# Carrying the score and softmax pipeline across the batch loop's back edge with a constant lead, and re-timing the projection and output pieces

A Trainium2 kernel in raw Bass, reviewed for correctness before it was run.

## The reference

~~~python
import numpy as np
import jax
import jax.numpy as jnp
def _softmax(x, axis=-1):
    return jax.nn.softmax(x, axis=axis)
def _gelu(x):
    return jax.nn.gelu(x, approximate=True)
def _silu(x):
    return jax.nn.silu(x)
def _sigmoid(x):
    return jax.nn.sigmoid(x)
def _layernorm(x, axis=-1, eps=1e-05):
    m = jnp.mean(x, axis=axis, keepdims=True)
    v = jnp.var(x, axis=axis, keepdims=True)
    return (x - m) / jnp.sqrt(v + eps)
def _scatter_add(tgt, idx, src, axis=0):
    return tgt.at[idx].add(src)
def _segment_sum(src, seg, n):
    return jax.ops.segment_sum(src, seg, n)
kernel_name = 'mk_adj_preln_d1_adj_r2_a94aad'
def setup_inputs(seed: int=0):
    np.random.seed(seed)
    _w = jnp.asarray
    def _rec_inputs():
        import jax
        import jax.numpy as jnp
        _gk = jax.random.key(seed)
        x = 7.22e-05 + 1 * jax.random.normal(jax.random.fold_in(_gk, 1), (8, 1024, 512), jnp.float32)
        _a = jax.random.bernoulli(jax.random.fold_in(_gk, 2), 0.015625, (8, 1024, 1024))
        _a = jnp.logical_or(_a, jnp.swapaxes(_a, -1, -2))
        _a = jnp.logical_or(_a, jnp.eye(1024, dtype=bool))
        _af = _a.astype(jnp.float32)
        _af = _af * jax.random.uniform(jax.random.fold_in(_gk, 3), (8, 1024, 1024), jnp.float32, 0.05, 4.42607)
        adj = _af
        return (x, adj)
    x, adj = _rec_inputs()
    def _L0_gnn_setup():
        import jax, jax.numpy as jnp
        import numpy as np
        NUM_HEADS = 16
        key = jax.random.key(seed)
        ks = jax.random.split(key, 7)
        B, N, D = (16, 256, 512)
        return {'x': jax.random.normal(ks[0], (B, N, D), dtype=jnp.float32), 'spatial_encoding': jax.random.normal(ks[1], (B, N, N), dtype=jnp.float32), 'edge_encoding': jax.random.normal(ks[2], (B, N, N), dtype=jnp.float32), 'Wq': jax.random.normal(ks[3], (D, D), dtype=jnp.float32) * D ** (-0.5), 'Wk': jax.random.normal(ks[4], (D, D), dtype=jnp.float32) * D ** (-0.5), 'Wv': jax.random.normal(ks[5], (D, D), dtype=jnp.float32) * D ** (-0.5), 'Wo': jax.random.normal(ks[6], (D, D), dtype=jnp.float32) * D ** (-0.5)}
    _L0_gnn_all = _L0_gnn_setup()
    _L0_gnn_in = {k: v for k, v in _L0_gnn_all.items() if k in ('Wq', 'Wk', 'Wv', 'Wo')}
    del _L0_gnn_all
    return {'x': x, 'adj': adj, 'L0_gnn_Wq': _L0_gnn_in['Wq'], 'L0_gnn_Wk': _L0_gnn_in['Wk'], 'L0_gnn_Wv': _L0_gnn_in['Wv'], 'L0_gnn_Wo': _L0_gnn_in['Wo']}
def reference(x, adj, L0_gnn_Wq, L0_gnn_Wk, L0_gnn_Wv, L0_gnn_Wo):
    import jax
    import jax.numpy as jnp
    def _L0_gnn_ref(x, spatial_encoding, edge_encoding, Wq, Wk, Wv, Wo):
        import jax, jax.numpy as jnp
        import numpy as np
        NUM_HEADS = 16
        B, N, D = x.shape
        H = NUM_HEADS
        hd = D // H
        scale = D ** (-0.5)
        def split_heads(t):
            return t.reshape(B, N, H, hd).transpose(0, 2, 1, 3)
        q = split_heads(x @ Wq.T)
        k = split_heads(x @ Wk.T)
        v = split_heads(x @ Wv.T)
        bias = (spatial_encoding + edge_encoding)[:, None]
        a = jnp.einsum('bhnd,bhmd->bhnm', q, k) * scale + bias
        row_nonzero = jnp.any(a != 0, axis=-1, keepdims=True)
        a = jnp.where(row_nonzero, a, -jnp.inf)
        p = jax.nn.softmax(a, axis=-1)
        p = jnp.where(jnp.isnan(p), 0.0, p)
        o = jnp.einsum('bhnm,bhmd->bhnd', p, v)
        o = o.transpose(0, 2, 1, 3).reshape(B, N, D)
        return o @ Wo.T
    h = jnp.maximum(_layernorm(x, axis=-1), 0.0)
    x = x + _L0_gnn_ref(h, adj, adj, L0_gnn_Wq, L0_gnn_Wk, L0_gnn_Wv, L0_gnn_Wo)
    return x
_drawn_inputs = setup_inputs
def setup_inputs(seed=0):
    import zlib
    import numpy as np
    out = dict(_drawn_inputs(seed))
    spreads = {}
    factors = {'L0_gnn_Wq': 3.331, 'L0_gnn_Wk': 3.282}
    for name, (base, spread) in spreads.items():
        noise = np.random.default_rng([zlib.crc32(name.encode()), seed]).standard_normal(out[name].shape)
        drawn = base * np.exp(spread * noise) if base else spread * noise
        out[name] = jnp.asarray(drawn.astype(out[name].dtype))
    for name, factor in factors.items():
        out[name] = (out[name] * factor).astype(out[name].dtype)
    return out
~~~

## The kernel before

This version passed the check below.

~~~python
from contextlib import ExitStack
import numpy as np
import concourse.bass as bass
from concourse import mybir
ALU = mybir.AluOpType
ACT = mybir.ActivationFunctionType
AX = mybir.AxisListType
F32 = mybir.dt.float32
F32R = mybir.dt.float32r
I32 = mybir.dt.int32
P = 128
B, N, D, HEADS = 8, 1024, 512, 16
HD = D // HEADS
HPG = P // HD
G = HEADS // HPG
NT = N // P
MC = N // P
DC = D // P
HALF = N // 2
UPG = NT * HPG
U = G * UPG
PAIR = 2 * HPG
NP = U // PAIR
LEAF = 64
EPS = 1e-5
NEWTON = 3
RSQRT_BITS = float(0x5F3759DF)
QSCALE = float(D) ** -0.5 / 2.0
HI, LO = 0, 1
PRODUCTS = ((HI, HI), (HI, LO), (LO, HI))
PROJECT = ((2, "k", 0), (5, "k", 1), (18, "q", 0), (21, "q", 1),
           (23, "v", 0), (25, "vt", 0), (27, "v", 1), (29, "vt", 1))
SIDE = [(g * UPG + s, kind, g + 1, i) for g in range(G - 1) for s, kind, i in PROJECT]
LAST = (G - 1) * UPG
SIDE += [(LAST + 2 * t, "ln", G, t) for t in range(NT)]
SIDE += [(LAST + s, kind, G, i) for s, kind, i in (
    (15, "out", 0), (17, "k", 0), (18, "out", 1), (19, "k", 1), (21, "q", 0), (23, "q", 1),
    (25, "out", 2), (26, "out", 3), (30, "out", 4), (31, "out", 5))]
SIDE += [(U, kind, G, i) for kind, i in (
    ("v", 0), ("vt", 0), ("v", 1), ("vt", 1), ("out", 6), ("out", 7))]
SIDE += [(PAIR * (n + 1), "r", 0, n) for n in range(NP)]
SIDE.sort(key=lambda s: (s[0], s[1] != "r"))
FIRST = [(0, "ln", 0, t) for t in range(NT)] + [(0, kind, 0, i) for _, kind, i in PROJECT]
SPLIT = ("k", "q", "ln")
N_SIDE, N_FIRST = len(SIDE), len(FIRST)
N_SPLIT = sum(s[1] in SPLIT for s in SIDE)
N_FIRST_SPLIT = sum(s[1] in SPLIT for s in FIRST)
STACKS = 4 * HPG
def at_slot(slot):
    for n, (at, kind, g, i) in enumerate(SIDE):
        if at == slot:
            yield n, sum(t[1] in SPLIT for t in SIDE[:n]), kind, g, i
def first_pieces():
    for n, (_, kind, g, i) in enumerate(FIRST):
        yield n, sum(t[1] in SPLIT for t in FIRST[:n]), kind, g, i
def number(kind, g, i):
    return next(n for n, s in enumerate(SIDE) if s[1:] == (kind, g, i))
def unit(u):
    g, s = divmod(u, UPG)
    return g, s // HPG, s % HPG
WEIGHTS = ("k", "q", "v")
def weight_load(kind, g):
    return len(WEIGHTS) * g + WEIGHTS.index(kind)
def adj_attention_block(nc, x, adj, wq, wk, wv, wo, y):
    with ExitStack() as ctx:
        def sb(name, shape, dt=F32):
            return ctx.enter_context(nc.sbuf_tensor(name, shape, dt))
        def sem(name):
            return ctx.enter_context(nc.semaphore(name))
        w_split = nc.dram_tensor("w_split", [3, G, P, 2 * DC * P], F32, kind="Internal").ap()
        o_split = nc.dram_tensor("o_split", [2, G, P, N], F32, kind="Internal").ap()
        ident = sb("ident", [P, P])
        hT = [sb("hT_hi", [P, DC, N], F32R), sb("hT_lo", [P, DC, N], F32R)]
        w_proj = sb("w_proj", [P, 2, 2, DC, P], F32R)
        w_out = sb("w_out", [P, 2, DC, D], F32R)
        qf = sb("qf", [P, 2, HALF], F32R)
        kf = sb("kf", [P, 2, HALF], F32R)
        vTh = sb("vTh", [P, HALF])
        q_stack = sb("q_stack", [P, HPG, N], F32R)
        k_stack = sb("k_stack", [P, 2, HPG, N], F32R)
        v_sb = sb("v_sb", [P, 2, MC, P])
        adj_sb = sb("adj_sb", [P, 2, N])
        neg_a = sb("neg_a", [P, 2, N])
        prob = sb("prob", [P, 2, N])
        probT = sb("probT", [P, HPG, MC, 2 * P])
        x_ln = sb("x_ln", [P, 2, D])
        x_res = sb("x_res", [P, 2, D])
        o_norm = sb("o_norm", [P, 2 * P])
        recT = sb("recT", [P, 2 * P])
        o_hl = sb("o_hl", [P, 2, 2 * P], F32R)
        o_in = sb("o_in", [P, 2, 2, G, P], F32R)
        tree = sb("tree", [P, 512 + 256 + 128])
        leaf = sb("leaf", [P, 2, PAIR, LEAF])
        neg_max = sb("neg_max", [P, 2, PAIR])
        neg_sum = sb("neg_sum", [P, PAIR])
        nonzero = sb("nonzero", [P, PAIR])
        rec_sum = sb("rec_sum", [P, PAIR])
        rec = sb("rec", [P, PAIR])
        row_sum = sb("row_sum", [P, 2, PAIR])
        rec_rep = sb("rec_rep", [P, 2, HPG, HD])
        bn = sb("bn", [P, 6])
        mean_var = sb("mean_var", [P, 2])
        var_eps, rstd, newton = sb("var_eps", [P, 1]), sb("rstd", [P, 1]), sb("newton", [P, 1])
        ps = ctx.enter_context(nc.psum_tensor("ps", [P, 8, HALF], F32))
        side = ps[:, 7, :]
        heads_out = ps[:, 6, 0:2 * P]
        s_apart = sem("waits_carried_apart")
        s_zero, s_ident = sem("ident_zeroed"), sem("ident_ready")
        s_wload = [sem(f"weights_loaded_{i}") for i in range(4)]
        s_wt, s_whi, s_wlo = sem("weights_turned"), sem("weights_hi"), sem("weights_lo")
        s_wst = sem("weights_stored")
        s_adj = [sem("adj_loaded_0"), sem("adj_loaded_1")]
        s_x = [sem("x_ln_loaded_0"), sem("x_ln_loaded_1")]
        s_xr = [sem("x_res_loaded_0"), sem("x_res_loaded_1")]
        s_wp = [sem("w_proj_loaded_0"), sem("w_proj_loaded_1")]
        s_oin = [sem("o_in_loaded_0"), sem("o_in_loaded_1")]
        s_kst = sem("k_stacked")
        s_qst = [sem("q_stacked_0"), sem("q_stacked_1")]
        s_qk, s_max, s_exp = sem("scores_ready"), sem("max_ready"), sem("probs_ready")
        s_tree1, s_leaf = sem("scores_read_by_gpsimd"), sem("leaf_ready")
        s_tree = sem("tree_step")
        s_turn = sem("probs_turned")
        s_copy = [sem("first_half_copied"), sem("second_half_copied")]
        s_rr, s_rstep = sem("rec_rep_ready"), sem("rec_step")
        s_pv = sem("heads_ready")
        s_norm, s_ohi, s_olo = sem("o_norm_ready"), sem("o_hi_ready"), sem("o_lo_ready")
        s_ost = sem("o_stored")
        s_piece, s_hi, s_evac = sem("piece_ready"), sem("piece_hi"), sem("piece_evacuated")
        s_bn, s_mv, s_ve, s_guess = sem("bn_ready"), sem("mean_var_ready"), sem("var_eps_ready"), sem("rstd_guessed")
        s_newton, s_xn = sem("newton_step"), sem("xn_ready")
        s_y = [sem("y_stored_0"), sem("y_stored_1")]
        w_dram = (wk, wq, wv, wo)
        w_stage = [hT[0][:].rearrange("p c (h e) -> p (c h) e", h=2), hT[1][:].rearrange("p c (h e) -> p (c h) e", h=2),
                   k_stack[:, 0].rearrange("p c (h e) -> p (c h) e", h=2), w_out[:].rearrange("p s c e -> p (s c) e")]
        w_raw = probT[:].rearrange("p h c n -> p (h c n)").rearrange("p (w o d) -> p w o d", w=4, o=DC)
        block = ctx.enter_context(nc.Block())
        def pieces_before(b):
            return 0 if b is None else N_FIRST + b * N_SIDE
        def splits_before(b):
            return 0 if b is None else N_FIRST_SPLIT + b * N_SPLIT
        def groups_before(b):
            return 0 if b is None else b * G
        def norms_before(b):
            return 0 if b is None else NT + b * NT
        def apart(eng):
            eng.sem_inc(s_apart, 1)
        @block.sync
        def _(sp):
            def load_weights(load):
                g, which = divmod(load, len(WEIGHTS))
                sp.dma_start(w_proj[:, load % 2].rearrange("p s c e -> p (s c e)").bitcast(F32),
                             w_split[which, g % G]).then_inc(s_wp[load % 2], 16)
            def stack(kind, g, half):
                cols = slice(half * HALF, (half + 1) * HALF)
                for h in range(HPG):
                    dims = slice(h * HD, (h + 1) * HD)
                    for r in range(4):
                        rows = slice(r * HD, (r + 1) * HD)
                        if kind == "k":
                            sp.dma_start(k_stack[rows, g % 2, h, cols].bitcast(F32),
                                         kf[dims, r % 2, :].bitcast(F32)).then_inc(s_kst, 16)
                        else:
                            sp.dma_start(q_stack[rows, h, cols].bitcast(F32),
                                         qf[dims, r // 2, :].bitcast(F32)).then_inc(s_qst[half], 16)
            def load_x(b, t):
                sp.dma_start(x_ln[:, t % 2, :], x[b, t * P:(t + 1) * P, :]).then_inc(s_x[t % 2], 16)
            def load_adj(b, t):
                sp.dma_start(adj_sb[:, t % 2, :], adj[b, t * P:(t + 1) * P, :]).then_inc(s_adj[t % 2], 16)
            def store_heads(b, n):
                cols = slice((n % 4) * 2 * P, (n % 4 + 1) * 2 * P)
                sp.wait_ge(s_ohi, b * NP + n + 1)
                apart(sp)
                sp.wait_ge(s_olo, b * NP + n + 1)
                apart(sp)
                sp.dma_start(o_split[:, n // 4, :, cols].rearrange("s p n -> p s n"),
                             o_hl[:].bitcast(F32)).then_inc(s_ost, 16)
            def load_out_inputs(b, t):
                rows = slice(t * P, (t + 1) * P)
                if t >= 2:
                    sp.wait_ge(s_y[t % 2], 16 * (b * (NT // 2) + t // 2))
                    apart(sp)
                sp.dma_start(x_res[:, t % 2, :], x[b, rows, :]).then_inc(s_xr[t % 2], 16)
                sp.wait_ge(s_ost, 16 * (b * NP + (G - 1) * 4 + t // 2 + 1))
                apart(sp)
                for part in (HI, LO):
                    sp.dma_start(o_in[:, t % 2, part].bitcast(F32), o_split[part, :, :, rows].rearrange("g p n -> p g n")
                                 ).then_inc(s_oin[t % 2], 16)
            def after_piece(b, xb, n, kind, g, i):
                done = pieces_before(b) + n + 1
                if kind == "ln" and i + 2 < NT:
                    sp.wait_ge(s_piece, done)
                    apart(sp)
                    load_x(xb, i + 2)
                if kind == "k" or (kind == "q" and (i == 0 or b is None)):
                    if b is not None and kind == "q":
                        sp.wait_ge(s_qk, b * U + (g - 1) * UPG + UPG // 2)
                        apart(sp)
                    sp.wait_ge(s_evac, done)
                    apart(sp)
                    stack(kind, g, i)
                if kind in WEIGHTS and i == 1:
                    sp.wait_ge(s_piece, done)
                    apart(sp)
                    load_weights(weight_load(kind, g) + 2)
                if kind == "out":
                    sp.wait_ge(s_evac, done)
                    apart(sp)
                    sp.dma_start(y[b, i * P:(i + 1) * P, :], x_res[:, i % 2, :]).then_inc(s_y[i % 2], 16)
            for i, w in enumerate(w_dram):
                sp.dma_start(w_raw[:, i], w.rearrange("(o p) d -> p o d", p=P)).then_inc(s_wload[i], 16)
            load_x(0, 0)
            load_x(0, 1)
            load_adj(0, 0)
            for i in range(len(WEIGHTS)):
                sp.wait_ge(s_whi, DC * (i + 1))
                sp.wait_ge(s_wlo, DC * (i + 1))
                for g in range(G):
                    sp.dma_start(w_split[i, g].rearrange("p (s e) -> p s e", e=P),
                                 w_stage[i][:, :, g * P:(g + 1) * P].bitcast(F32)).then_inc(s_wst, 16)
            sp.wait_ge(s_wst, 16 * len(WEIGHTS) * G)
            load_weights(0)
            load_weights(1)
            for n, _, kind, g, i in first_pieces():
                after_piece(None, 0, n, kind, g, i)
            with sp.Fori(0, B) as b:
                nb = (b + 1) % B
                for u in range(U):
                    g, s = divmod(u, UPG)
                    if s % HPG == 0:
                        t = u // HPG + 1
                        if u:
                            sp.wait_ge(s_max, b * U + u)
                            apart(sp)
                        load_adj(b if t < NT * G else nb, t % NT)
                    if u > 0:
                        for n, _, kind, pg, i in at_slot(u - 1):
                            after_piece(b, nb, n, kind, pg, i)
                    if s == UPG - 1:
                        sp.wait_ge(s_qk, b * U + (g + 1) * UPG)
                        apart(sp)
                        sp.wait_ge(s_evac, pieces_before(b) + number("q", g + 1, 1) + 1)
                        apart(sp)
                        stack("q", g + 1, 1)
                    if u >= PAIR + 3 and (u - 3) % PAIR == 0:
                        store_heads(b, (u - 3) // PAIR - 1)
                    if u in (LAST - 4, LAST - 3):
                        load_x(nb, u - LAST + 4)
                    for t, at in ((0, 12), (1, 12), (2, 20), (3, 21), (4, 28), (5, 29)):
                        if u == LAST + at:
                            load_out_inputs(b, t)
                for n, _, kind, pg, i in at_slot(U - 1):
                    after_piece(b, nb, n, kind, pg, i)
                store_heads(b, NP - 1)
                load_out_inputs(b, NT - 2)
                load_out_inputs(b, NT - 1)
                for n, _, kind, pg, i in at_slot(U):
                    after_piece(b, nb, n, kind, pg, i)
                for i in range(2):
                    sp.wait_ge(s_y[i], 16 * (b * (NT // 2) + NT // 2))
                    apart(sp)
            for i in range(2):
                sp.wait_ge(s_y[i], 16 * B * NT // 2)
                apart(sp)
                sp.wait_ge(s_wp[i], 16 * (B * G * len(WEIGHTS) // 2 + (3 if i == 0 else 2)))
                apart(sp)
            sp.wait_ge(s_adj[0], 16 * (B * G * NT // 2 + 1))
            apart(sp)
        @block.gpsimd
        def _(pool):
            def rstd_of(k):
                pool.wait_ge(s_guess, k + 1)
                for step in range(NEWTON):
                    done = (k * NEWTON + step) * 4
                    pool.tensor_tensor(newton[:], rstd[:], rstd[:], ALU.mult).then_inc(s_newton, 1)
                    pool.wait_ge(s_newton, done + 1)
                    pool.tensor_tensor(newton[:], newton[:], var_eps[:], ALU.mult).then_inc(s_newton, 1)
                    pool.wait_ge(s_newton, done + 2)
                    apart(pool)
                    pool.tensor_scalar(newton[:], newton[:], -0.5, 1.5, ALU.mult, ALU.add).then_inc(s_newton, 1)
                    pool.wait_ge(s_newton, done + 3)
                    pool.tensor_tensor(rstd[:], rstd[:], newton[:], ALU.mult).then_inc(s_newton, 1)
                    if step + 1 < NEWTON:
                        pool.wait_ge(s_newton, done + 4)
            pool.memset(ident[:], 0.0).then_inc(s_zero, 1)
            pool.wait_ge(s_zero, 1)
            pool.affine_select(out=ident[:], in_=ident[:], compare_op=ALU.not_equal, fill=1.0, base=0,
                               pattern=[[-1, P]], channel_multiplier=1).then_inc(s_ident, 1)
            for t in range(NT):
                rstd_of(t)
            with pool.Fori(0, B) as b:
                for u in range(U):
                    n = u // PAIR
                    done = b * U + u
                    pool.wait_ge(s_max, done + 1)
                    pool.tensor_tensor(tree[:, 0:512], neg_a[:, u % 2, 0:512], neg_a[:, u % 2, 512:1024],
                                       ALU.add).then_inc(s_tree1, 1)
                    pool.wait_ge(s_tree1, done + 1)
                    pool.tensor_tensor(tree[:, 512:768], tree[:, 0:256], tree[:, 256:512],
                                       ALU.add).then_inc(s_tree, 1)
                    pool.wait_ge(s_tree, done * 2 + 1)
                    pool.tensor_tensor(tree[:, 768:896], tree[:, 512:640], tree[:, 640:768],
                                       ALU.add).then_inc(s_tree, 1)
                    pool.wait_ge(s_tree, done * 2 + 2)
                    pool.tensor_tensor(leaf[:, n % 2, u % PAIR, :], tree[:, 768:832], tree[:, 832:896],
                                       ALU.add).then_inc(s_leaf, 1)
                    if u >= LAST - 1 and (u - LAST) % 2 and (u - LAST + 1) // 2 < NT:
                        rstd_of(norms_before(b) + (u - LAST + 1) // 2)
        @block.tensor
        def _(pe):
            def scores(b, u):
                g, t, h = unit(u)
                if u >= 2:
                    pe.wait_ge(s_max, b * U + u - 1)
                if u % UPG == 0:
                    pe.wait_ge(s_kst, 16 * 2 * STACKS * (b * G + g + 1))
                    pe.wait_ge(s_qst[0], 16 * STACKS * (b * G + g + 1))
                if u % UPG == UPG // 2:
                    pe.wait_ge(s_qst[1], 16 * STACKS * (b * G + g + 1))
                for half in range(2):
                    mm = pe.matmul(ps[:, 2 * (u % 2) + half, :], q_stack[:, h, t * P:(t + 1) * P],
                                   k_stack[:, g % 2, h, half * HALF:(half + 1) * HALF], start=True, stop=True)
                mm.then_inc(s_qk, 1)
            def turn_probs(b, u):
                pe.wait_ge(s_exp, b * U + u + 1)
                for half in range(2):
                    if u:
                        pe.wait_ge(s_copy[half], b * U + u)
                    for c in range(4):
                        mm = pe.transpose(ps[:, 4 + half, c * P:(c + 1) * P],
                                          prob[:, u % 2, (4 * half + c) * P:(4 * half + c + 1) * P], ident[:])
                    mm.then_inc(s_turn, 1)
            def times_v(b, n):
                g = n // 4
                if n:
                    pe.wait_ge(s_norm, b * NP + n)
                pe.wait_ge(s_copy[0], b * U + PAIR * (n + 1))
                pe.wait_ge(s_copy[1], b * U + PAIR * (n + 1))
                pe.wait_ge(s_evac, pieces_before(b) + (number("vt", g, 1) + 1 if g else 0))
                for c in range(MC):
                    for h in range(HPG):
                        mm = pe.matmul(ps[h * HD:(h + 1) * HD, 6, 0:2 * P], v_sb[:, g % 2, c, h * HD:(h + 1) * HD],
                                       probT[:, h, c, :], start=(c == 0), stop=(c == MC - 1))
                mm.then_inc(s_pv, 1)
            def piece(b, n, kind, g, i):
                if n or b is not None:
                    pe.wait_ge(s_evac, pieces_before(b) + n)
                if kind in WEIGHTS:
                    load = weight_load(kind, g)
                    if i == 0:
                        loads = 0 if b is None else b * (G * len(WEIGHTS) // 2)
                        pe.wait_ge(s_wp[load % 2], 16 * (loads + load // 2 + 1))
                    for k, (c, (pw, ph)) in enumerate((c, p) for c in range(DC) for p in PRODUCTS):
                        mm = pe.matmul(side, w_proj[:, load % 2, pw, c, :], hT[ph][:, c, i * HALF:(i + 1) * HALF],
                                       start=(k == 0), stop=(k == DC * len(PRODUCTS) - 1))
                elif kind == "vt":
                    for c in range(4):
                        mm = pe.transpose(side[:, c * P:(c + 1) * P], vTh[:, c * P:(c + 1) * P], ident[:])
                elif kind == "ln":
                    pe.wait_ge(s_xn, norms_before(b) + i + 1)
                    for c in range(DC):
                        mm = pe.transpose(side[:, c * P:(c + 1) * P], x_ln[:, i % 2, c * P:(c + 1) * P], ident[:])
                elif kind == "r":
                    pe.wait_ge(s_rr, b * NP + i + 1)
                    for j in range(2):
                        mm = pe.transpose(side[:, j * P:(j + 1) * P],
                                          rec_rep[:, j].rearrange("p h d -> p (h d)"), ident[:])
                else:
                    pe.wait_ge(s_oin[i % 2], 32 * (b * (NT // 2) + i // 2 + 1))
                    for k, (c, (po, pw)) in enumerate((c, p) for c in range(G) for p in PRODUCTS):
                        mm = pe.matmul(side, o_in[:, i % 2, po, c, :], w_out[:, pw, c, :],
                                       start=(k == 0), stop=(k == G * len(PRODUCTS) - 1))
                mm.then_inc(s_piece, 1)
            pe.wait_ge(s_ident, 1)
            for k in range(4 * DC):
                w, ic = divmod(k, DC)
                if ic == 0:
                    pe.wait_ge(s_wload[w], 16)
                if k >= 4:
                    pe.wait_ge(s_wlo, k - 3)
                for oc in range(DC):
                    mm = pe.transpose(ps[:, k % 4, oc * P:(oc + 1) * P],
                                      w_raw[:, w, oc, ic * P:(ic + 1) * P], ident[:])
                mm.then_inc(s_wt, 1)
            pe.wait_ge(s_wlo, 4 * DC)
            for n, _, kind, g, i in first_pieces():
                piece(None, n, kind, g, i)
            with pe.Fori(0, B) as b:
                scores(b, 0)
                scores(b, 1)
                for u in range(U):
                    if u + 2 < U:
                        scores(b, u + 2)
                    turn_probs(b, u)
                    if u and u % PAIR == 0:
                        times_v(b, u // PAIR - 1)
                    for n, _, kind, g, i in at_slot(u):
                        piece(b, n, kind, g, i)
                times_v(b, NP - 1)
                for n, _, kind, g, i in at_slot(U):
                    piece(b, n, kind, g, i)
        @block.scalar
        def _(act):
            def probs(b, u):
                n = u // PAIR
                act.wait_ge(s_max, b * U + u + 1)
                if u >= 2:
                    act.wait_ge(s_turn, (b * U + u - 1) * 2)
                act.activation(prob[:, u % 2, :], neg_a[:, u % 2, :], ACT.Exp,
                               bias=neg_max[:, n % 2, u % PAIR:u % PAIR + 1], scale=-1.0,
                               accum_out=row_sum[:, n % 2, u % PAIR:u % PAIR + 1]).then_inc(s_exp, 1)
            def copy_turned(b, u):
                _, t, h = unit(u)
                act.wait_ge(s_turn, (b * U + u) * 2 + 1)
                if u >= PAIR:
                    act.wait_ge(s_pv, b * NP + u // PAIR)
                act.copy(probT[:, h, 0:4, (t % 2) * P:(t % 2 + 1) * P],
                         ps[:, 4, :].rearrange("p (c n) -> p c n", n=P)).then_inc(s_copy[0], 1)
            def split_hi(b, n, m, kind, g, i):
                if kind not in SPLIT:
                    return
                act.wait_ge(s_piece, pieces_before(b) + n + 1)
                if kind == "k":
                    if b is not None or i:
                        act.wait_ge(s_kst, 16 * STACKS * (groups_before(b) * 2 + 2 * g + i))
                    act.copy(kf[:, HI, :], side).then_inc(s_hi, 1)
                elif kind == "q":
                    if b is not None or i:
                        act.wait_ge(s_qst[1 - i], 16 * STACKS * (groups_before(b) + g + i))
                    act.mul(qf[:, HI, :], side, QSCALE).then_inc(s_hi, 1)
                else:
                    act.activation(hT[HI][:, :, i * P:(i + 1) * P], side.rearrange("p (c n) -> p c n", n=P),
                                   ACT.Relu).then_inc(s_hi, 1)
            def heads_hi(b, n):
                act.wait_ge(s_norm, b * NP + n + 1)
                if n:
                    act.wait_ge(s_ost, 16 * (b * NP + n))
                act.copy(o_hl[:, HI, :], o_norm[:]).then_inc(s_ohi, 1)
            for k in range(4 * DC):
                w, ic = divmod(k, DC)
                act.wait_ge(s_wt, k + 1)
                act.copy(w_stage[w][:, HI * DC + ic, :], ps[:, k % 4, :]).then_inc(s_whi, 1)
            act.wait_ge(s_wst, 16 * len(WEIGHTS) * G)
            for n, m, kind, g, i in first_pieces():
                split_hi(None, n, m, kind, g, i)
            with act.Fori(0, B) as b:
                probs(b, 0)
                for u in range(U):
                    if u + 1 < U:
                        probs(b, u + 1)
                    if u:
                        for n, m, kind, g, i in at_slot(u - 1):
                            split_hi(b, n, m, kind, g, i)
                    copy_turned(b, u)
                    if u > PAIR and u % PAIR == 1:
                        heads_hi(b, u // PAIR - 1)
                heads_hi(b, NP - 1)
                for n, m, kind, g, i in at_slot(U):
                    split_hi(b, n, m, kind, g, i)
        @block.vector
        def _(dve):
            def bias_and_max(b, u):
                _, t, _ = unit(u)
                n = u // PAIR
                tile = u // HPG
                dve.wait_ge(s_qk, b * U + u + 1)
                if u % HPG == 0:
                    dve.wait_ge(s_adj[tile % 2], 16 * (b * (G * NT // 2) + tile // 2 + 1))
                if u >= 2:
                    dve.wait_ge(s_exp, b * U + u - 1)
                    dve.wait_ge(s_tree1, b * U + u - 1)
                apart(dve)
                dve.tensor_tensor_reduce(
                    neg_a[:, u % 2, :], ps[:, 2 * (u % 2):2 * (u % 2) + 2, :].rearrange("p h m -> p (h m)"),
                    adj_sb[:, tile % 2, :], -2.0, 3.0e38, ALU.add, ALU.min,
                    neg_max[:, n % 2, u % PAIR:u % PAIR + 1]).then_inc(s_max, 1)
            def copy_turned(b, u):
                _, t, h = unit(u)
                dve.wait_ge(s_turn, (b * U + u) * 2 + 2)
                if u >= PAIR:
                    dve.wait_ge(s_pv, b * NP + u // PAIR)
                dve.tensor_copy(probT[:, h, 4:8, (t % 2) * P:(t % 2 + 1) * P],
                                ps[:, 5, :].rearrange("p (c n) -> p c n", n=P)).then_inc(s_copy[1], 1)
            def reciprocals(b, n):
                steps = (b * NP + n) * 5
                dve.wait_ge(s_leaf, b * U + PAIR * (n + 1))
                dve.wait_ge(s_exp, b * U + PAIR * (n + 1))
                dve.tensor_reduce(neg_sum[:], leaf[:, n % 2], AX.X, ALU.add).then_inc(s_rstep, 1)
                dve.reciprocal(rec_sum[:], row_sum[:, n % 2]).then_inc(s_rstep, 1)
                dve.tensor_scalar(nonzero[:], neg_max[:, n % 2], 0.0, None, ALU.not_equal).then_inc(s_rstep, 1)
                dve.wait_ge(s_rstep, steps + 3)
                dve.scalar_tensor_tensor(nonzero[:], neg_sum[:], 0.0, nonzero[:], ALU.not_equal, ALU.max
                                         ).then_inc(s_rstep, 1)
                dve.wait_ge(s_rstep, steps + 4)
                dve.tensor_tensor(rec[:], nonzero[:], rec_sum[:], ALU.mult).then_inc(s_rstep, 1)
                dve.wait_ge(s_rstep, steps + 5)
                dve.tensor_copy(rec_rep[:].rearrange("p j h d -> p (j h) d"),
                                rec[:].unsqueeze(2).to_broadcast([P, PAIR, HD])).then_inc(s_rr, 1)
            def tile_stats(b, t):
                k = norms_before(b) + t
                loads = (t // 2 + 1) if b is None else (b * (NT // 2) + NT // 2 + t // 2 + 1)
                dve.wait_ge(s_x[t % 2], 16 * loads)
                dve.bn_stats(bn[:], x_ln[:, t % 2, :]).then_inc(s_bn, 1)
                dve.wait_ge(s_bn, k + 1)
                apart(dve)
                dve.bn_aggr(mean_var[:], bn[:]).then_inc(s_mv, 1)
                dve.wait_ge(s_mv, k + 1)
                dve.tensor_scalar(var_eps[:], mean_var[:, 1:2], EPS, None, ALU.add).then_inc(s_ve, 1)
                dve.wait_ge(s_ve, k + 1)
                dve.tensor_scalar(rstd[:].bitcast(I32), var_eps[:].bitcast(I32), -0.5, RSQRT_BITS,
                                  ALU.mult, ALU.add).then_inc(s_guess, 1)
            def tile_norm(b, t):
                k = norms_before(b) + t
                dve.wait_ge(s_newton, (k + 1) * NEWTON * 4)
                dve.tensor_scalar(x_ln[:, t % 2, :], x_ln[:, t % 2, :], mean_var[:, 0:1], rstd[:, 0:1],
                                  ALU.subtract, ALU.mult).then_inc(s_xn, 1)
            def evacuate(b, n, m, kind, g, i):
                dve.wait_ge(s_piece, pieces_before(b) + n + 1)
                if kind in SPLIT:
                    dve.wait_ge(s_hi, splits_before(b) + m + 1)
                side_c = side.rearrange("p (c n) -> p c n", n=P)
                if kind == "k":
                    op = dve.scalar_tensor_tensor(kf[:, LO, :], side, 1.0, kf[:, HI, :].bitcast(F32),
                                                  ALU.mult, ALU.subtract)
                elif kind == "q":
                    op = dve.scalar_tensor_tensor(qf[:, LO, :], side, QSCALE, qf[:, HI, :].bitcast(F32),
                                                  ALU.mult, ALU.subtract)
                elif kind == "ln":
                    rows = slice(i * P, (i + 1) * P)
                    op = dve.scalar_tensor_tensor(hT[LO][:, :, rows], side_c, 0.0, hT[HI][:, :, rows].bitcast(F32),
                                                  ALU.max, ALU.subtract)
                elif kind == "v":
                    op = dve.tensor_copy(vTh[:], side)
                elif kind == "vt":
                    op = dve.tensor_copy(v_sb[:, g % 2, 4 * i:4 * i + 4, :], side_c)
                elif kind == "r":
                    op = dve.tensor_copy(recT[:], side[:, 0:2 * P])
                else:
                    dve.wait_ge(s_xr[i % 2], 16 * (b * (NT // 2) + i // 2 + 1))
                    op = dve.tensor_tensor(x_res[:, i % 2, :], side, x_res[:, i % 2, :], ALU.add)
                op.then_inc(s_evac, 1)
                if kind == "r":
                    dve.wait_ge(s_pv, b * NP + i + 1)
                    dve.wait_ge(s_evac, pieces_before(b) + n + 1)
                    dve.tensor_tensor(o_norm[:], heads_out, recT[:], ALU.mult).then_inc(s_norm, 1)
            def heads_lo(b, n):
                dve.wait_ge(s_ohi, b * NP + n + 1)
                dve.tensor_tensor(o_hl[:, LO, :], o_norm[:], o_hl[:, HI, :].bitcast(F32), ALU.subtract
                                  ).then_inc(s_olo, 1)
            for k in range(4 * DC):
                w, ic = divmod(k, DC)
                dve.wait_ge(s_whi, k + 1)
                dve.scalar_tensor_tensor(w_stage[w][:, LO * DC + ic, :], ps[:, k % 4, :], 1.0,
                                         w_stage[w][:, HI * DC + ic, :].bitcast(F32),
                                         ALU.mult, ALU.subtract).then_inc(s_wlo, 1)
            dve.wait_ge(s_wst, 16 * len(WEIGHTS) * G)
            for n, m, kind, g, i in first_pieces():
                if kind == "ln":
                    tile_stats(None, i)
                    tile_norm(None, i)
                evacuate(None, n, m, kind, g, i)
            with dve.Fori(0, B) as b:
                bias_and_max(b, 0)
                for u in range(U):
                    if u + 1 < U:
                        bias_and_max(b, u + 1)
                    if u % PAIR == 2 and u > PAIR:
                        heads_lo(b, u // PAIR - 1)
                    if u:
                        for n, m, kind, g, i in at_slot(u - 1):
                            evacuate(b, n, m, kind, g, i)
                    if u >= LAST and (u - LAST) % 2 == 0 and (u - LAST) // 2 < NT:
                        tile_norm(b, (u - LAST) // 2)
                    copy_turned(b, u)
                    if u and u % PAIR == 0:
                        reciprocals(b, u // PAIR - 1)
                    if u >= LAST - 1 and (u - LAST) % 2 and (u - LAST + 1) // 2 < NT:
                        tile_stats(b, (u - LAST + 1) // 2)
                reciprocals(b, NP - 1)
                for n, m, kind, g, i in at_slot(U - 1):
                    evacuate(b, n, m, kind, g, i)
                for n, m, kind, g, i in at_slot(U):
                    evacuate(b, n, m, kind, g, i)
                    if kind == "r":
                        heads_lo(b, NP - 1)
_INS = ["x", "adj", "L0_gnn_Wq", "L0_gnn_Wk", "L0_gnn_Wv", "L0_gnn_Wo"]
def kernel(**inputs):
    import concourse.bacc as bacc
    from concourse.bass_utils import run_bass_kernel_spmd
    nc = bacc.Bacc("TRN2", target_bir_lowering=False, num_devices=1)
    arrays, args = {}, []
    for name in _INS:
        a = np.ascontiguousarray(inputs[name])
        arrays[f"in_{name}"] = a
        args.append(nc.dram_tensor(f"in_{name}", a.shape, mybir.dt.from_np(a.dtype), kind="ExternalInput").ap())
    out = nc.dram_tensor("out_y", (B, N, D), F32, kind="ExternalOutput").ap()
    adj_attention_block(nc, *args, out)
    r = run_bass_kernel_spmd(nc, [arrays], core_ids=[0])
    return r.results[0]["out_y"]
~~~

## The change

The scores, bias-and-max and exp stages used to drain and restart at each batch. The change issues the first units before the loop and then always runs ahead, so that units 128 and 129 of one trip are units 0 and 1 of the next batch. TensorE and VectorE share a lead of two units, and ScalarE keeps its lead of one. The projection and output pieces move to new slots, so that the next group's stacks are ready in time and the tail of a batch is better filled.

~~~diff
--- before.py
+++ after.py
@@ -27,18 +27,19 @@
 RSQRT_BITS = float(0x5F3759DF)
 QSCALE = float(D) ** -0.5 / 2.0
 HI, LO = 0, 1
 PRODUCTS = ((HI, HI), (HI, LO), (LO, HI))
-PROJECT = ((2, "k", 0), (5, "k", 1), (18, "q", 0), (21, "q", 1),
+PROJECT = ((1, "k", 0), (6, "k", 1), (15, "q", 0), (20, "q", 1),
            (23, "v", 0), (25, "vt", 0), (27, "v", 1), (29, "vt", 1))
 SIDE = [(g * UPG + s, kind, g + 1, i) for g in range(G - 1) for s, kind, i in PROJECT]
 LAST = (G - 1) * UPG
 SIDE += [(LAST + 2 * t, "ln", G, t) for t in range(NT)]
 SIDE += [(LAST + s, kind, G, i) for s, kind, i in (
-    (15, "out", 0), (17, "k", 0), (18, "out", 1), (19, "k", 1), (21, "q", 0), (23, "q", 1),
-    (25, "out", 2), (26, "out", 3), (30, "out", 4), (31, "out", 5))]
+    (16, "k", 0), (17, "out", 0), (19, "out", 1), (21, "k", 1), (24, "q", 0), (25, "out", 2),
+    (27, "out", 3), (29, "q", 1), (31, "out", 4))]
 SIDE += [(U, kind, G, i) for kind, i in (
-    ("v", 0), ("vt", 0), ("v", 1), ("vt", 1), ("out", 6), ("out", 7))]
+    ("v", 0), ("vt", 0), ("out", 5), ("v", 1), ("vt", 1), ("out", 6), ("out", 7))]
+LEAD = 2
 SIDE += [(PAIR * (n + 1), "r", 0, n) for n in range(NP)]
 SIDE.sort(key=lambda s: (s[0], s[1] != "r"))
 FIRST = [(0, "ln", 0, t) for t in range(NT)] + [(0, kind, 0, i) for _, kind, i in PROJECT]
 SPLIT = ("k", "q", "ln")
@@ -244,9 +245,9 @@
                     if u >= PAIR + 3 and (u - 3) % PAIR == 0:
                         store_heads(b, (u - 3) // PAIR - 1)
                     if u in (LAST - 4, LAST - 3):
                         load_x(nb, u - LAST + 4)
-                    for t, at in ((0, 12), (1, 12), (2, 20), (3, 21), (4, 28), (5, 29)):
+                    for t, at in ((0, 13), (1, 13), (2, 21), (3, 21), (4, 29), (5, 29)):
                         if u == LAST + at:
                             load_out_inputs(b, t)
                 for n, _, kind, pg, i in at_slot(U - 1):
                     after_piece(b, nb, n, kind, pg, i)
@@ -383,14 +384,13 @@
                 mm.then_inc(s_wt, 1)
             pe.wait_ge(s_wlo, 4 * DC)
             for n, _, kind, g, i in first_pieces():
                 piece(None, n, kind, g, i)
+            for u in range(LEAD):
+                scores(0, u)
             with pe.Fori(0, B) as b:
-                scores(b, 0)
-                scores(b, 1)
                 for u in range(U):
-                    if u + 2 < U:
-                        scores(b, u + 2)
+                    scores(b, u + LEAD)
                     turn_probs(b, u)
                     if u and u % PAIR == 0:
                         times_v(b, u // PAIR - 1)
                     for n, _, kind, g, i in at_slot(u):
@@ -441,13 +441,12 @@
                 act.copy(w_stage[w][:, HI * DC + ic, :], ps[:, k % 4, :]).then_inc(s_whi, 1)
             act.wait_ge(s_wst, 16 * len(WEIGHTS) * G)
             for n, m, kind, g, i in first_pieces():
                 split_hi(None, n, m, kind, g, i)
+            probs(0, 0)
             with act.Fori(0, B) as b:
-                probs(b, 0)
                 for u in range(U):
-                    if u + 1 < U:
-                        probs(b, u + 1)
+                    probs(b, u + 1)
                     if u:
                         for n, m, kind, g, i in at_slot(u - 1):
                             split_hi(b, n, m, kind, g, i)
                     copy_turned(b, u)
@@ -557,13 +556,13 @@
                 if kind == "ln":
                     tile_stats(None, i)
                     tile_norm(None, i)
                 evacuate(None, n, m, kind, g, i)
+            for u in range(LEAD):
+                bias_and_max(0, u)
             with dve.Fori(0, B) as b:
-                bias_and_max(b, 0)
                 for u in range(U):
-                    if u + 1 < U:
-                        bias_and_max(b, u + 1)
+                    bias_and_max(b, u + LEAD)
                     if u % PAIR == 2 and u > PAIR:
                         heads_lo(b, u // PAIR - 1)
                     if u:
                         for n, m, kind, g, i in at_slot(u - 1):
~~~

## The check

The check is the build for the chip, then a run in the instruction-level simulator with its race detector on. The run must end, and the outputs must be finite and agree with the reference within bounds. The ways it can end:

A. it passes
B. a data race: two accesses to the same memory (SBUF, PSUM or DRAM) that nothing orders, a PSUM bank conflict among them
C. a semaphore race: a wait that different increments can meet, or an increment or clear that is not ordered with a wait and can change what the wait sees
D. deadlock or hang: instructions wait on each other for ever, whether the build finds the cycle, the simulator stops, or the run times out
E. NaN or inf turns up in an output or on the way
F. wrong values: finite, but they differ from the reference by more than the check allows
G. a read of memory that was never written or still holds another tile's data, or an access out of bounds
H. the build refuses the kernel: no space, an operand or instruction that the hardware rules do not allow, or a check of the builder such as low-precision accumulation
I. the chip stops the program with an error

## The review, before the run

**Wrapped indices.** `unit(128)` gives g=4, t=0, h=0, so `k_stack[:, g % 2]` is slot 0, where the group-4 k pieces are stacked. The waits in `scores` become `b * G + 5`, the next batch's first group. On the last trip that is 33 groups, and 33 are stacked. Safe.

**Score banks.** Every in-loop `scores(b, u + LEAD)` has an index of at least 2, so `pe.wait_ge(s_max, b * U + u - 1)` always guards banks 0 to 3. The two calls before the loop follow `pe.wait_ge(s_wlo, 4 * DC)`. Safe.

**neg_a, adj_sb.** `bias_and_max` waits on `s_exp` and `s_tree1` for unit u-2. Tile 32 needs `s_adj[0]` at 16·(16b+17), and the sync engine loads it at u=124. Safe.

**neg_max, row_sum.** The slot of block n is next written by unit 8(n+2), at VectorE iteration 8(n+1)+6. `reciprocals(b, n)` runs earlier, at 8(n+1). Safe.

**prob.** `probs(b+1, 1)` carries no `s_turn` wait. It follows `heads_hi(b, NP - 1)`, which depends through `s_norm`, `s_pv` and `s_copy[1]` on both halves of the last transpose. Safe.

**kf, qf, q_stack, w_proj.** The thresholds count stacks, loads, pieces or score units, and the order of pieces within each kind is unchanged. Moving q0 to slot 15 keeps its `s_qk` wait for the first half of the group. Safe.

**Numerics, shapes, dtypes.** The instructions have the same shapes and dtypes as before; their order moves, and the wrapped units of the last trip are extra work that no batch uses.

**Progress between TensorE and VectorE (least trusted).** All side pieces share bank 7, so `piece` begins with `pe.wait_ge(s_evac, pieces_before(b) + n)`: every earlier piece must be evacuated. VectorE evacuates slot v in iteration v+1, after the `bias_and_max` at the head of that iteration.

- Before, that head was unit v+2, whose scores TensorE issues at the start of iteration v, ahead of the slot's pieces.
- Now it is unit v+3, whose scores TensorE issues at the start of iteration v+1, after all pieces of slot v.

With one piece in a slot this still works: the piece needs only earlier slots, evacuated by VectorE iteration v at the latest. With two pieces in a slot, the second needs the first evacuated, and that evacuation now sits behind scores queued behind the second piece.

Doubled slots exist. `r` falls on multiples of 8, and `(LAST + 2 * t, "ln", G, t)` puts `ln` on 96 and 104. The new table also puts k0 on 112 and q0 on 120. Groups 0 to 2 use offsets 1, 6, 15, 20, 23, 25, 27 and 29, none a multiple of 8, so slot 96 is the first.

At slot 96 of trip 0:
- 24 projection pieces and 11 `r` pieces come earlier, so `r` 11 has index 35 and `ln` 0 has index 36.
- TensorE issues `r` 11, then waits for `s_evac` ≥ 16+36 = 52. The count is 51.
- VectorE iteration 97 opens with `bias_and_max(b, 99)`, waiting for `s_qk` ≥ 100. TensorE has issued 2 + 97 score units, so the count is 99.
- `scores(b, 99)` opens TensorE iteration 97, behind the blocked `ln` piece. The evacuation of `r` 11 is behind the blocked VectorE wait.

Neither count can move: TensorE alone raises `s_qk` and VectorE alone raises `s_evac`. ScalarE, GpSimd and the sync engine can break neither wait. The Trainium skill's "Debugging Trainium Hangs" lists an unsatisfiable set of semaphore waits as a cause of hangs, and this is one. It occurs in the first batch, before any wrapped unit runs. No unordered access shows up in the work before slot 96.

A: 3%, B: 2%, C: 1%, D: 92%, E: 0%, F: 1%, G: 0%, H: 1%, I: 0%.

Forecast: D

## The result

The version deadlocked.

~~~text
DeadlockException: Deadlock detected!
simulate(): machine quiescent with 7 timeline(s) still parked — deadlock:
  core 0 I-11593: parked on SemWait { wait: SyncWait { sync_type: semaphore, id: 124, ant_name: Some("scores_ready"), wait_mode: sem_ge_reg, wait_value: None, wait_reg: Some("DVE_tmp_11589") }, receive_overhead_ns: 11 }
  core 0 I-12607: parked on DeviceAcquire { device: Engine { engine: Pool, component: WAIT_STAGE }, role: OTHER, parts: DeviceParts { mask: 65535, mode: 0 } }
  core 0 I-12670: parked on SemWait { wait: SyncWait { sync_type: semaphore, id: 142, ant_name: Some("piece_evacuated"), wait_mode: sem_ge_reg, wait_value: None, wait_reg: Some("PE_tmp_6590") }, receive_overhead_ns: 12 }
  core 0 I-2978: parked on SemWait { wait: SyncWait { sync_type: semaphore, id: 146, ant_name: Some("rstd_guessed"), wait_mode: sem_ge_reg, wait_value: None, wait_reg: Some("Pool_tmp_2975") }, receive_overhead_ns: 35 }
  core 0 I-722: parked on SemWait { wait: SyncWait { sync_type: semaphore, id: 140, ant_name: Some("piece_ready"), wait_mode: sem_ge_reg, wait_value: None, wait_reg: Some("SP_tmp_719") }, receive_overhead_ns: 0 }
  core 0 I-9027: parked on SemWait { wait: SyncWait { sync_type: semaphore, id: 140, ant_name: Some("piece_ready"), wait_mode: sem_ge_reg, wait_value: None, wait_reg: Some("Activation_tmp_9024") }, receive_overhead_ns: 8 }
  core 0 I-9029: parked on DeviceAcquire { device: Engine { engine: Activation, component: WAIT_STAGE }, role: OTHER, parts: DeviceParts { mask: 65535, mode: 0 } }
  Core 0: DVE waits for PE, PE waits for DVE.
  The program has branches, so an instruction said to be still to come may never run.
  Core 0: DVE is stuck at I-11593 (EventSemaphore, just before kernel.py:471): scores_ready (Sem124) is 99 and must be >= 100. PE I-4137 (Matmult, kernel.py:321) adds 1 on each pass of its loop, and PE is stuck in that loop at I-12670; 127 more instructions would add to it.
  Core 0: PE is stuck at I-12670 (FusedRegOps, just before kernel.py:362): piece_evacuated (Sem142) is 51 and must be >= 52. DVE I-9723 (TensorScalarPtr, kernel.py:521) adds 1 on each pass of its loop, and DVE is stuck in that loop at I-11593; 63 more instructions would add to it.
  Core 0: PL is stuck at I-2978 (TensorTensor, kernel.py:275): rstd_guessed (Sem146) is 9 and must be >= 10. DVE I-11549 (TensorScalarPtr, kernel.py:508) adds 1 on each pass of its loop, and DVE is stuck in that loop at I-11593; 7 more instructions would add to it.
[cut]
~~~

## The repair

A later version passed the same check. Against the failing version:

~~~diff
--- before.py
+++ after.py
@@ -32,15 +32,16 @@
            (23, "v", 0), (25, "vt", 0), (27, "v", 1), (29, "vt", 1))
 SIDE = [(g * UPG + s, kind, g + 1, i) for g in range(G - 1) for s, kind, i in PROJECT]
 LAST = (G - 1) * UPG
-SIDE += [(LAST + 2 * t, "ln", G, t) for t in range(NT)]
+SIDE += [(LAST + 2 * t + 1, "ln", G, t) for t in range(NT)]
 SIDE += [(LAST + s, kind, G, i) for s, kind, i in (
-    (16, "k", 0), (17, "out", 0), (19, "out", 1), (21, "k", 1), (24, "q", 0), (25, "out", 2),
-    (27, "out", 3), (29, "q", 1), (31, "out", 4))]
+    (17, "k", 0), (18, "out", 0), (19, "out", 1), (22, "k", 1), (25, "out", 2), (26, "q", 0),
+    (27, "out", 3), (30, "q", 1), (31, "out", 4))]
 SIDE += [(U, kind, G, i) for kind, i in (
     ("v", 0), ("vt", 0), ("out", 5), ("v", 1), ("vt", 1), ("out", 6), ("out", 7))]
 LEAD = 2
 SIDE += [(PAIR * (n + 1), "r", 0, n) for n in range(NP)]
 SIDE.sort(key=lambda s: (s[0], s[1] != "r"))
+assert all(sum(s[0] == u for s in SIDE) <= 1 for u in range(U))
 FIRST = [(0, "ln", 0, t) for t in range(NT)] + [(0, kind, 0, i) for _, kind, i in PROJECT]
 SPLIT = ("k", "q", "ln")
 N_SIDE, N_FIRST = len(SIDE), len(FIRST)
@@ -253,9 +254,10 @@
                     after_piece(b, nb, n, kind, pg, i)
                 store_heads(b, NP - 1)
                 load_out_inputs(b, NT - 2)
-                load_out_inputs(b, NT - 1)
                 for n, _, kind, pg, i in at_slot(U):
                     after_piece(b, nb, n, kind, pg, i)
+                    if kind == "out" and i == NT - 3:
+                        load_out_inputs(b, NT - 1)
                 for i in range(2):
                     sp.wait_ge(s_y[i], 16 * (b * (NT // 2) + NT // 2))
                     apart(sp)
@@ -304,8 +306,8 @@
                     pool.wait_ge(s_tree, done * 2 + 2)
                     pool.tensor_tensor(leaf[:, n % 2, u % PAIR, :], tree[:, 768:832], tree[:, 832:896],
                                        ALU.add).then_inc(s_leaf, 1)
-                    if u >= LAST - 1 and (u - LAST) % 2 and (u - LAST + 1) // 2 < NT:
-                        rstd_of(norms_before(b) + (u - LAST + 1) // 2)
+                    if u >= LAST and (u - LAST) % 2 == 0 and (u - LAST) // 2 < NT:
+                        rstd_of(norms_before(b) + (u - LAST) // 2)
         @block.tensor
         def _(pe):
             def scores(b, u):
@@ -567,13 +569,13 @@
                     if u:
                         for n, m, kind, g, i in at_slot(u - 1):
                             evacuate(b, n, m, kind, g, i)
-                    if u >= LAST and (u - LAST) % 2 == 0 and (u - LAST) // 2 < NT:
+                    if u > LAST and (u - LAST) % 2 and (u - LAST) // 2 < NT:
                         tile_norm(b, (u - LAST) // 2)
                     copy_turned(b, u)
                     if u and u % PAIR == 0:
                         reciprocals(b, u // PAIR - 1)
-                    if u >= LAST - 1 and (u - LAST) % 2 and (u - LAST + 1) // 2 < NT:
-                        tile_stats(b, (u - LAST + 1) // 2)
+                    if u >= LAST and (u - LAST) % 2 == 0 and (u - LAST) // 2 < NT:
+                        tile_stats(b, (u - LAST) // 2)
                 reciprocals(b, NP - 1)
                 for n, m, kind, g, i in at_slot(U - 1):
                     evacuate(b, n, m, kind, g, i)
~~~

## Which parts matter

Each of these was run through the same check:

- the repair without its part at lines 44 to 44 (from `FIRST = [(0, "ln", 0, t) for t in range(NT)] + [(0, kind, 0, i) for _,`) of the failing version: passed the check
- the repair without its part at lines 575 to 576 (from `if u >= LAST - 1 and (u - LAST) % 2 and (u - LAST + 1) // 2 < NT:`) of the failing version: passed the check
- only the part of the repair at lines 44 to 44 (from `FIRST = [(0, "ln", 0, t) for t in range(NT)] + [(0, kind, 0, i) for _,`) of the failing version: was refused by the build ("AssertionError:  /   line 44, in <module>: assert all(sum(s[0] == u for s in SIDE) <= 1 for u in range(U))")
- the repair without its part at lines 35 to 38 (from `SIDE += [(LAST + 2 * t, "ln", G, t) for t in range(NT)]`) of the failing version: was refused by the build ("AssertionError:  /   line 44, in <module>: assert all(sum(s[0] == u for s in SIDE) <= 1 for u in range(U))")
- only the part of the repair at lines 35 to 38 (from `SIDE += [(LAST + 2 * t, "ln", G, t) for t in range(NT)]`) of the failing version: deadlocked, as before
- only the part of the repair at lines 256 to 259 (from `load_out_inputs(b, NT - 1)`) of the failing version: deadlocked, as before

## Why

Two kinds of circular wait are in the change. The printed report shows the first. The second is read from the code and fits the runs of parts.

**The reported deadlock.** All side pieces share `side = ps[:, 7, :]`, so `piece` opens with `pe.wait_ge(s_evac, pieces_before(b) + n)`: every earlier piece must be evacuated. For v below 127, VectorE evacuates slot v in iteration v+1, behind the head of that iteration. The change made that head `bias_and_max(b, u + LEAD)`, which needs unit v+3. TensorE issues unit v+3 at the start of iteration v+1, after all pieces of slot v. In the passing version the head needed unit v+2, issued before the slot's pieces.

Such a slot with two pieces therefore closes a cycle. `(LAST + 2 * t, "ln", G, t)` puts `ln` 0 on slot 96, where `PAIR * (n + 1)` already puts `r` 11.

- TensorE, iteration 96, issues `r` 11 and then waits in `ln` 0. The earlier pieces are 24 projections and `r` 0 to `r` 11, so it needs 16 + 36 = 52. Evacuated so far are 16 + 24 + 11 = 51. The tool prints "is 51 and must be >= 52".
- VectorE, iteration 97, waits in `bias_and_max(0, 99)` for `s_qk` ≥ 100. TensorE has issued units 0 to 98, so the tool prints "is 99 and must be >= 100".
- In TensorE's code `scores(0, 99)` comes after the waiting `ln` piece. In VectorE's code the evacuation of `r` 11 comes after the waiting head.

The other parked engines follow. GpSimd waits for a tenth `s_guess`, which `tile_stats(b, 1)` raises in VectorE iteration 97 behind the blocked head. ScalarE and sync wait for a piece.

**The second circular wait.** The new table moves `out` 5 from slot 127 to slot U. The sync engine runs `load_out_inputs(b, NT - 1)` before it handles slot U. For t = 7 in trip 0 this waits for `s_y[1]` ≥ 16·3 = 48, which means `out` 1, 3 and 5 stored. The store of `out` 5 is issued by sync itself, later, in `after_piece` for slot U. The count stops at 32. The reported run stopped before reaching this point.

**The repair.**

- The new slots (lines 35 to 38) move `ln`, k0 and q0 off the multiples of 8, so no loop slot holds more than one piece. Alone they still deadlocked; that run's report is not printed, but the second wait accounts for it.
- The part at lines 256 to 259 loads tile 7's inputs only after `out` 5 has been stored. Alone it still deadlocked, as slot 96 stays doubled.
- The `assert` changes no instruction, and the repair without it passed. It does guard the rule: alone, or with the old slots, it refuses the build.
- The later `tile_stats` (lines 575 to 576) is not needed: the repair without it passed.
- The later `rstd_of` and `tile_norm` match the shifted `ln` slots. No run isolates them, and in the code the old timing seems to work if `tile_stats` keeps its old timing too.

The first two parts cure the waits by removing the cycles; no check is silenced. The smallest repair the evidence suggests is those two together, a combination not run.

## On a chip

A chip would very likely hang too: each engine runs its own in-order code, and neither count can rise once both engines wait. This rests on the code and on the Trainium skill's "Debugging Trainium Hangs", which lists an unsatisfiable set of semaphore waits as a cause of hangs; no run on a chip is shown.

## The review in hindsight

The forecast was right, and the printed counts match it exactly: 51 against 52 on `piece_evacuated` and 99 against 100 on `scores_ready`. The deciding step was to compare where the scores for VectorE's head are issued before and after the change: "Now it is unit v+3, whose scores TensorE issues at the start of iteration v+1, after all pieces of slot v." Listing the slots that hold two pieces then gave slot 96.

There is one real gap. The review stopped at the first cycle and never counted `s_y` against the new output slots. `out` 5 now sits in slot U, while `load_out_inputs(b, NT - 1)` stands before slot U in the sync code and waits for the third store on `s_y[1]`. That self-wait could be read before any run. Moving the slots alone would not have been enough, as the run of that part shows.

## What to carry to other kernels

When one stage of an engine's loop is made to run further ahead of the rest of that loop, find for each wait at the head of an iteration where its increment now stands in the other engine's code, and whether work between the two needs something queued behind that wait. Check slots that hold more than one item of a single-buffered resource; here, with the new lead, at most one piece per loop slot worked and two did not, although the earlier version passed with two in slot 96. When a schedule table is re-timed, re-count every wait in the issuing engine too, since an item moved later can end up behind a wait for its own completion. After finding one deadlock, keep looking: in this change, fixing either part alone still deadlocked.
